# Ordering of PSUM bank reuse between the last slice-weight copies and the attention phase on the tensor engine

A Trainium2 kernel in raw Bass, reviewed for correctness before it was run.

## The reference

~~~python
import numpy as np
import jax
import jax.numpy as jnp
def _softmax(x, axis=-1):
    return jax.nn.softmax(x, axis=axis)
def _gelu(x):
    return jax.nn.gelu(x, approximate=True)
def _silu(x):
    return jax.nn.silu(x)
def _sigmoid(x):
    return jax.nn.sigmoid(x)
def _layernorm(x, axis=-1, eps=1e-05):
    m = jnp.mean(x, axis=axis, keepdims=True)
    v = jnp.var(x, axis=axis, keepdims=True)
    return (x - m) / jnp.sqrt(v + eps)
def _scatter_add(tgt, idx, src, axis=0):
    return tgt.at[idx].add(src)
def _segment_sum(src, seg, n):
    return jax.ops.segment_sum(src, seg, n)
kernel_name = 'mk_gnn_ffn_d1_gnn_r8_f3a2f8'
def setup_inputs(seed: int=0):
    np.random.seed(seed)
    _w = jnp.asarray
    def _rec_inputs():
        import jax
        import jax.numpy as jnp
        _gk = jax.random.key(seed)
        x = -0.0003713 + 1 * jax.random.normal(jax.random.fold_in(_gk, 1), (6250, 256), jnp.float32)
        _s = jax.random.randint(jax.random.fold_in(_gk, 2), (50000,), 0, 6250, jnp.int32)
        _d = jax.random.randint(jax.random.fold_in(_gk, 3), (50000,), 0, 6250, jnp.int32)
        _loop = jnp.arange(6250, dtype=jnp.int32)
        src = jnp.concatenate([_s, _d, _loop])
        dst = jnp.concatenate([_d, _s, _loop])
        _o = jnp.argsort(dst, stable=True)
        src = src[_o]
        dst = dst[_o]
        return (x, src, dst)
    x, src, dst = _rec_inputs()
    def _L0_gnn_setup():
        import jax, jax.numpy as jnp
        import numpy as np
        N = 6250
        E = 100000
        D_IN = 256
        D_H = 512
        D_OUT = 256
        key = jax.random.key(seed)
        ks = jax.random.split(key, 12)
        s = lambda d: 1.0 / np.sqrt(d)
        x = jax.random.normal(ks[0], (N, D_IN), dtype=jnp.float32)
        edge_index = jax.random.randint(ks[1], (2, E), 0, N, dtype=jnp.int64)
        W_rel = jax.random.uniform(ks[2], (D_IN, D_H), jnp.float32, -s(D_IN), s(D_IN))
        b_rel = jax.random.uniform(ks[3], (D_H,), jnp.float32, -s(D_IN), s(D_IN))
        W_root = jax.random.uniform(ks[4], (D_IN, D_H), jnp.float32, -s(D_IN), s(D_IN))
        W_ih = jax.random.uniform(ks[5], (4 * D_H, D_H), jnp.float32, -s(D_H), s(D_H))
        W_hh = jax.random.uniform(ks[6], (4 * D_H, D_H), jnp.float32, -s(D_H), s(D_H))
        b_ih = jax.random.uniform(ks[7], (4 * D_H,), jnp.float32, -s(D_H), s(D_H))
        b_hh = jax.random.uniform(ks[8], (4 * D_H,), jnp.float32, -s(D_H), s(D_H))
        W_fc = jax.random.uniform(ks[9], (D_H, D_OUT), jnp.float32, -s(D_H), s(D_H))
        b_fc = jax.random.uniform(ks[10], (D_OUT,), jnp.float32, -s(D_H), s(D_H))
        return {'x': x, 'edge_index': edge_index, 'W_rel': W_rel, 'b_rel': b_rel, 'W_root': W_root, 'W_ih': W_ih, 'W_hh': W_hh, 'b_ih': b_ih, 'b_hh': b_hh, 'W_fc': W_fc, 'b_fc': b_fc}
    _L0_gnn_all = _L0_gnn_setup()
    _L0_gnn_in = {k: v for k, v in _L0_gnn_all.items() if k in ('W_rel', 'b_rel', 'W_root', 'W_ih', 'W_hh', 'b_ih', 'b_hh', 'W_fc', 'b_fc')}
    del _L0_gnn_all
    def _L0_ffn_setup():
        import jax, jax.numpy as jnp
        import numpy as np
        DIM = 256
        H = 8
        D = 64
        G = 64
        INNER = H * D
        SCALE = D ** (-0.5)
        key = jax.random.key(seed)
        ks = jax.random.split(key, 12)
        B, N = (4, 2048)
        x = jax.random.normal(ks[0], (B, N, DIM), dtype=jnp.float32)
        s = lambda fan_in: 1.0 / np.sqrt(fan_in)
        W_fx = jax.random.normal(ks[1], (DIM, INNER), dtype=jnp.float32) * s(DIM)
        b_fx = jnp.zeros((INNER,), dtype=jnp.float32)
        W_x = jax.random.normal(ks[2], (DIM, INNER), dtype=jnp.float32) * s(DIM)
        b_x = jnp.zeros((INNER,), dtype=jnp.float32)
        A = jax.random.normal(ks[3], (G, D), dtype=jnp.float32)
        Q, _ = jnp.linalg.qr(A.T)
        W_slice = Q[:, :G].astype(jnp.float32)
        b_slice = jnp.zeros((G,), dtype=jnp.float32)
        W_q = jax.random.normal(ks[4], (D, D), dtype=jnp.float32) * s(D)
        W_k = jax.random.normal(ks[5], (D, D), dtype=jnp.float32) * s(D)
        W_v = jax.random.normal(ks[6], (D, D), dtype=jnp.float32) * s(D)
        W_out = jax.random.normal(ks[7], (INNER, DIM), dtype=jnp.float32) * s(INNER)
        b_out = jnp.zeros((DIM,), dtype=jnp.float32)
        temperature = jnp.ones((1, H, 1, 1), dtype=jnp.float32) * 0.5
        return {'x': x, 'W_fx': W_fx, 'b_fx': b_fx, 'W_x': W_x, 'b_x': b_x, 'W_slice': W_slice, 'b_slice': b_slice, 'W_q': W_q, 'W_k': W_k, 'W_v': W_v, 'W_out': W_out, 'b_out': b_out, 'temperature': temperature}
    _L0_ffn_all = _L0_ffn_setup()
    _L0_ffn_in = {k: v for k, v in _L0_ffn_all.items() if k in ('W_fx', 'b_fx', 'W_x', 'b_x', 'W_slice', 'b_slice', 'W_q', 'W_k', 'W_v', 'W_out', 'b_out', 'temperature')}
    del _L0_ffn_all
    return {'x': x, 'src': src, 'dst': dst, 'L0_gnn_W_rel': _L0_gnn_in['W_rel'], 'L0_gnn_b_rel': _L0_gnn_in['b_rel'], 'L0_gnn_W_root': _L0_gnn_in['W_root'], 'L0_gnn_W_ih': _L0_gnn_in['W_ih'], 'L0_gnn_W_hh': _L0_gnn_in['W_hh'], 'L0_gnn_b_ih': _L0_gnn_in['b_ih'], 'L0_gnn_b_hh': _L0_gnn_in['b_hh'], 'L0_gnn_W_fc': _L0_gnn_in['W_fc'], 'L0_gnn_b_fc': _L0_gnn_in['b_fc'], 'L0_ffn_W_fx': _L0_ffn_in['W_fx'], 'L0_ffn_b_fx': _L0_ffn_in['b_fx'], 'L0_ffn_W_x': _L0_ffn_in['W_x'], 'L0_ffn_b_x': _L0_ffn_in['b_x'], 'L0_ffn_W_slice': _L0_ffn_in['W_slice'], 'L0_ffn_b_slice': _L0_ffn_in['b_slice'], 'L0_ffn_W_q': _L0_ffn_in['W_q'], 'L0_ffn_W_k': _L0_ffn_in['W_k'], 'L0_ffn_W_v': _L0_ffn_in['W_v'], 'L0_ffn_W_out': _L0_ffn_in['W_out'], 'L0_ffn_b_out': _L0_ffn_in['b_out'], 'L0_ffn_temperature': _L0_ffn_in['temperature']}
def reference(x, src, dst, L0_gnn_W_rel, L0_gnn_b_rel, L0_gnn_W_root, L0_gnn_W_ih, L0_gnn_W_hh, L0_gnn_b_ih, L0_gnn_b_hh, L0_gnn_W_fc, L0_gnn_b_fc, L0_ffn_W_fx, L0_ffn_b_fx, L0_ffn_W_x, L0_ffn_b_x, L0_ffn_W_slice, L0_ffn_b_slice, L0_ffn_W_q, L0_ffn_W_k, L0_ffn_W_v, L0_ffn_W_out, L0_ffn_b_out, L0_ffn_temperature):
    import jax
    import jax.numpy as jnp
    def _L0_gnn_ref(x, edge_index, W_rel, b_rel, W_root, W_ih, W_hh, b_ih, b_hh, W_fc, b_fc):
        import jax, jax.numpy as jnp
        import numpy as np
        N = 6250
        E = 100000
        D_IN = 256
        D_H = 512
        D_OUT = 256
        src, dst = (edge_index[0], edge_index[1])
        agg = jax.ops.segment_sum(x[src], dst, num_segments=N)
        h = jax.nn.relu(agg @ W_rel + b_rel + x @ W_root)
        gates = h @ W_ih.T + b_ih + b_hh
        i, f, g, o = jnp.split(gates, 4, axis=-1)
        c = jax.nn.sigmoid(i) * jnp.tanh(g)
        h_lstm = jax.nn.sigmoid(o) * jnp.tanh(c)
        return h_lstm @ W_fc + b_fc
    def _L0_ffn_ref(x, W_fx, b_fx, W_x, b_x, W_slice, b_slice, W_q, W_k, W_v, W_out, b_out, temperature):
        import jax, jax.numpy as jnp
        import numpy as np
        DIM = 256
        H = 8
        D = 64
        G = 64
        INNER = H * D
        SCALE = D ** (-0.5)
        B, N, _ = x.shape
        fx_mid = (x @ W_fx + b_fx).reshape(B, N, H, D).transpose(0, 2, 1, 3)
        x_mid = (x @ W_x + b_x).reshape(B, N, H, D).transpose(0, 2, 1, 3)
        temp = jnp.clip(temperature, 0.1, 5.0)
        slice_weights = jax.nn.softmax((x_mid @ W_slice + b_slice) / temp, axis=-1)
        slice_norm = slice_weights.sum(axis=2)
        slice_token = jnp.einsum('bhnc,bhng->bhgc', fx_mid, slice_weights)
        slice_token = slice_token / (slice_norm[..., None] + 1e-05)
        q = slice_token @ W_q
        k = slice_token @ W_k
        v = slice_token @ W_v
        attn = jax.nn.softmax(jnp.einsum('bhgc,bhkc->bhgk', q, k) * SCALE, axis=-1)
        out_slice = jnp.einsum('bhgk,bhkc->bhgc', attn, v)
        out_x = jnp.einsum('bhgc,bhng->bhnc', out_slice, slice_weights)
        out_x = out_x.transpose(0, 2, 1, 3).reshape(B, N, INNER)
        return out_x @ W_out + b_out
    edge_index = jnp.stack([src, dst])
    x = x + _L0_gnn_ref(_layernorm(x, axis=-1), edge_index, L0_gnn_W_rel, L0_gnn_b_rel, L0_gnn_W_root, L0_gnn_W_ih, L0_gnn_W_hh, L0_gnn_b_ih, L0_gnn_b_hh, L0_gnn_W_fc, L0_gnn_b_fc)
    x = x + _L0_ffn_ref(_layernorm(x, axis=-1)[None], L0_ffn_W_fx, L0_ffn_b_fx, L0_ffn_W_x, L0_ffn_b_x, L0_ffn_W_slice, L0_ffn_b_slice, L0_ffn_W_q, L0_ffn_W_k, L0_ffn_W_v, L0_ffn_W_out, L0_ffn_b_out, L0_ffn_temperature)[0]
    return x
_drawn_inputs = setup_inputs
def setup_inputs(seed=0):
    import zlib
    import numpy as np
    out = dict(_drawn_inputs(seed))
    spreads = {'L0_ffn_b_fx': (0.0, 0.1),
     'L0_ffn_b_x': (0.0, 0.8),
     'L0_ffn_b_slice': (0.0, 2.0),
     'L0_ffn_b_out': (0.0, 0.1),
     'L0_ffn_temperature': (0.5, 0.6)}
    factors = {'L0_gnn_b_rel': 8.0,
     'L0_gnn_b_ih': 8.0,
     'L0_gnn_b_hh': 8.0,
     'L0_ffn_W_x': 8.0,
     'L0_ffn_W_slice': 8.0,
     'L0_ffn_W_q': 8.0,
     'L0_ffn_W_k': 8.0}
    for name, (base, spread) in spreads.items():
        noise = np.random.default_rng([zlib.crc32(name.encode()), seed]).standard_normal(out[name].shape)
        drawn = base * np.exp(spread * noise) if base else spread * noise
        out[name] = jnp.asarray(drawn.astype(out[name].dtype))
    for name, factor in factors.items():
        out[name] = (out[name] * factor).astype(out[name].dtype)
    return out
~~~

## The kernel before

This version failed with a data race:

~~~text
PsumBankConflict: PSUM bank conflict (core 0): PE WRITE(ps) and the earlier Activation READ(ps) both use PSUM bank 2, partitions 0-31, and nothing orders them: the earlier instruction is Activation instruction #1088 and engine PE is only synchronized with Activation instructions through #1087. Two engines may not access one 2048-byte PSUM bank within the same 32-partition quadrant at the same time, reads included and whether or not their bytes overlap (here partitions 0-127 on Activation and 0-63 on PE): the bank is one single-ported RAM per partition and the hardware does not arbitrate. On trn2 the NEFF runs to completion and NRT reports TRAINIUM_NC_ERROR_TYPE_PSUM_COLLISION (NRT_EXEC_COMPLETED_WITH_ERR, code 1004), a colliding read can return corrupted data and a colliding Activation or DVE write is mostly dropped; measured for every pairing of a PE write, an Activation read or write and a DVE read or write in one block, clean across quadrants and across banks. Order the two with a semaphore wait, or put them on different banks. (neuron-cc's scheduler fences such pairs, in a pass concourse does not run; Tile serializes the accesses to each PSUM bank.)
Prior Instruction I-1816 : ACT Activation wait:S[swt_mm]>=49 out=[dt.float32@swt_set:[[1000, 128], [1, 500]]] in=[dt.float32@ps_set+1024:[[4096, 128], [128, 4], [1, 125]], 0, 1, 0] func=ActivationFunctionType.Copy  update:S[swt_done]++1
[cut]
~~~

Parts that the change does not touch are left out, as marked.

~~~python
from contextlib import ExitStack
import concourse.bass as bass
from concourse import mybir
F32 = mybir.dt.float32
F32R = mybir.dt.float32r
F16 = mybir.dt.float16
I32 = mybir.dt.int32
ALU = mybir.AluOpType
ACT = mybir.ActivationFunctionType
AX = mybir.AxisListType
ds = bass.ds
P = 128
EPS = 1e-5
def build_program(nc, a, out):
    N, C = a["x"].shape
    (E,) = a["src"].shape
    HID = a["W_rel"].shape[1]
    G = a["W_slice"].shape[1]
    D = a["W_slice"].shape[0]
    H = a["temperature"].shape[1]
    HG = H * G
    WN = 125
    NW = N // WN
    NP = NW // 2
    CH = 18
    HALF = CH // 2
    LANDS = ((0, 1, 2), (3, 4, 5), (6, 7, 8))
    LAND = 48
    LISTS = (64, 48)
    CAP = CH * P
    MIX = 3
    OWN0 = CH - MIX
    OWN1 = 17
    SLOTS = OWN0 + MIX + OWN1
    HOT1 = MIX + OWN1
    LOW0 = OWN0 * P
    PCAP = SLOTS * P
    ROUNDS = -(-E // CAP)
    GW = 5
    NG = NW // GW
    EP = max(E + 2 * CAP, ROUNDS * CAP)
    ER = E // WN
    NOWHERE = 8191
    KT = HID // P
    CT = C // P
    GATES = (0, 2, 3)
    MT = 3 * KT
    SCALE = float(D) ** -0.5
    FB = 4
    FN = NP // FB
    assert NG * GW == NW
    assert NP == FB * FN + 1
    assert NW * WN == N and 2 * NP == NW and ER * WN == E and N <= NOWHERE
    RP = N // P
    LR = 4
    NCH = RP // LR
    REST = N - RP * P
    assert NCH * LR == RP
    with ExitStack() as ctx:
        def sb(name, shape, dt=F32):
            return ctx.enter_context(nc.sbuf_tensor(name, shape, dt))
        def sem(name):
            return ctx.enter_context(nc.semaphore(name))
        def dram(name, shape, dt):
            return nc.dram_tensor(name, shape, dt).ap()
# ... lines 66 to 69 left out
        res = dram("res", [N, C], F32)
        swt_d = dram("swt_d", [NP, P, 2 * KT * WN], F32)
        wih_h = sb("wih_h", [P, KT, MT, P], F32R)
        wih_l = sb("wih_l", [P, KT, MT, P], F32R)
# ... lines 74 to 175 left out
        ps = ctx.enter_context(nc.psum_tensor("ps", [P, 8, 512], F32))
        SUM_A, SUM_B, XA, XX, HA, HB, TOK = 0, 1, 2, 3, 4, 5, 6
# ... lines 178 to 215 left out
        lg_mm, lg_sub, lg_exp, sm_step, sw_done, norm_add, sw_hi, sw_lo = (
            sem(n) for n in ("lg_mm", "lg_sub", "lg_exp", "sm_step", "sw_done", "norm_add", "sw_hi", "sw_lo"))
        swt_mm, swt_done, swt_st, tok_mm = sem("swt_mm"), sem("swt_done"), sem("swt_st"), sem("tok_mm")
        ld_att, att_pe, att_v, att_a = sem("ld_att"), sem("att_pe"), sem("att_v"), sem("att_a")
        f_in = [sem(f"f_in{k}") for k in range(FB)]
# ... lines 221 to 228 left out
        V_TKS, V_TOKENS, V_TOKT, V_QK, ATT_SUB, V_ATT, V_V, V_ATTT, V_OST, V_VLO = 1, 7, 8, 10, 12, 15, 16, 17, 18, 20
        PE_V = 9
# ... lines 231 to 233 left out
        PARTS = ((0, 112), (112, WN))
# ... lines 235 to 238 left out
        def turns(turn):
            turn(0, True, False, False, True)
            turn(1, True, True, False, True)
            turn(2, True, True, True, True)
            return (3, NP - 1)
        def last_turns(turn):
            turn(NP - 1, True, True, True, False)
            turn(NP, False, True, True, False)
            turn(NP + 1, False, False, True, False)
        def three(eng, dst, wh, wl, xh, xl, first, last):
            eng.matmul(dst, wh, xh, start=first, stop=False)
# ... lines 250 to 252 left out
        def _(sp):
# ... lines 254 to 344 left out
            def load_attention():
                sp.wait_ge(sum_done[1], NP)
                sp.dma_start(wfx, a["W_fx"].rearrange("(k p) n -> p k n", p=P)).then_inc(ld_att, 16)
                sp.dma_start(wout, a["W_out"].rearrange("(h p) n -> p h n", p=D)).then_inc(ld_att, 16)
# ... lines 349 to 351 left out
            def turn(t, gather, gnn, ffn, ahead):
                if isinstance(t, int) and t == NP:
                    load_attention()
                if gather:
# ... lines 356 to 396 left out
            last_turns(turn)
            sp.wait_ge(res_st, 32 * NP)
            sp.wait_ge(swt_st, 16 * NP)
            def f_load(n, k):
                p = FB * n + k
# ... lines 402 to 407 left out
                for u, v in PARTS:
                    sp.dma_start(fres[k][u:v], pair_rows(res, p, C)[u:v]).then_inc(f_res[k], 16)
            sp.wait_ge(cell_out, KT * NP)
            sp.wait_ge(hl_lo, 2 * NP)
            sp.wait_ge(x2t_mm, NP)
            sp.wait_ge(x2_lo, NP)
            for k in range(FB):
                f_load(0, k)
# ... lines 416 to 430 left out
        NCONST = 8
# ... lines 432 to 440 left out
        def _(pool):
# ... lines 442 to 501 left out
            gathers(0)
            with pool.Fori(1, NP) as p:
                gathers(p)
        @block.scalar
        def _(act):
# ... lines 507 to 584 left out
            def copy_swt(p, e):
                act.wait_ge(swt_mm, 2 * p + e + 1)
                act.activation(swt[:, e, :, :], bank_valid(XA + e), ACT.Copy).then_inc(swt_done, 1)
            def high_hl(p, q):
                if q == 0:
# ... lines 590 to 592 left out
            def turn(t, gather, gnn, ffn, ahead):
# ... lines 594 to 629 left out
                if ffn:
                    p = t - 2
                    copy_swt(p, 1)
                    act.wait_ge(swt_done, 2 * p + 2)
                    act.dma_start(swt_d[ds(p, 1)].rearrange("a p n -> p (a n)"),
                                  swt[:, :, :, :].rearrange("p e j n -> p (e j n)")).then_inc(swt_st, 16)
# ... lines 636 to 639 left out
            def f_high(n, k):
                act.wait_ge(f_in[k], 16 * n + 16)
                act.wait_ge(f_mm[k], n + 1)
                act.activation(fsw_h[k], fsw[k], ACT.Copy).then_inc(f_hi[k], 1)
            act.wait_ge(tok_mm, NP)
            for k in range(FB):
                f_high(0, k)
# ... lines 647 to 666 left out
        def _(pe):
# ... lines 668 to 695 left out
            pe.transpose(ps[0:1, 1, 64:64 + NW + 1], col[0:NW + 1, 3:4], ident[0:NW + 1, 0:NW + 1]).then_inc(plan_pe, 1)
            pe.wait_ge(plan_done, 2)
            general = pe.value_load(flag_i[0:1, 0:1], min_val=0, max_val=1)
            with pe.If(general):
                pe.sem_inc(gen_mm, 2)
                pe.wait_ge(wxs_c, 3)
                with pe.Fori(0, NG) as g:
                    pe.wait_ge(gen_sum, g * GW + 1)
                    for b in gen_bank:
                        pe.matmul(ps[:, b, :], zeros[:, 0:P], zeros, start=True, stop=False)
                    with pe.Fori(0, ROUNDS) as r:
                        n = g * ROUNDS + r
                        for i, b in enumerate(gen_bank):
                            pe.wait_ge(gen_hot, n * GW + i + 1)
                            if i == 0:
                                for k in range(3):
                                    pe.wait_ge(gen_rows[k], n * (16 * CH // 3) + 16 * CH // 3)
                            for j in range(CH):
                                last = pe.matmul(ps[0:WN, b, :], oneh[:, i % 2 * CH + j, 0:WN], ring[:, j, :],
                                                 start=False, stop=False, skip_group_check=True)
                            last.then_inc(gen_mm, 1)
                    for b in gen_bank:
                        last = pe.matmul(ps[:, b, :], zeros[:, 0:P], zeros, start=False, stop=True)
                    last.then_inc(gen_zero, 1)
            for n in range(MT):
                s = n % (MT // 2)
                pe.wait_ge(ld_wih, 16 * (MT // 2) * (1 + n // (MT // 2)))
                if n < 2:
                    pe.wait_ge(wxs_c, 3)
                else:
                    pe.wait_ge(wprep_h, n)
                    pe.wait_ge(wprep_l, n)
                for k in range(KT):
                    last = pe.transpose(ps[:, XA + n % 2, k * P:(k + 1) * P], raw[:, s * HID + k * P:s * HID + (k + 1) * P],
                                        ident[:, :])
                last.then_inc(wprep_t, 1)
            def sums_of(p, e, k):
                if k == 0:
                    pe.wait_ge(hot_done[e], p + 1)
                if e and k == 0:
                    for m in range(MIX):
                        pe.matmul(ps[0:WN, SUM_B, :], oneh[:, CH + m, 0:WN], ring[:, OWN0 + m, :],
                                  start=(m == 0), stop=False)
                for q in range(3):
                    pe.wait_ge(rows_in[e][k][q], landed(e, k, q) * p + landed(e, k, q))
                    for j in in_group(e, k, q):
                        hot = CH + MIX + j if e else j
                        last = pe.matmul(ps[0:WN, SUM_A + e, :], oneh[:, hot, 0:WN], ring[:, e * CH + j, :],
                                         start=(hot == 0), stop=(hot in (CH - 1, CH + HOT1 - 1)))
                last.then_inc(half_used[e] if k == 0 else sum_done[e], 1)
            def transpose_x(p, swt_before):
                for e in range(2):
                    pe.wait_ge(agg_done[e], p + 1)
                pe.wait_ge(xn_in, 32 * p + 32)
                if swt_before is not None:
                    after(pe, swt_done, swt_before)
                for e in range(2):
                    for q in range(2):
                        for hh in range(CT):
                            pe.transpose(xx16[:, hh, q, e * P:e * P + WN],
                                         xn16[0:WN, e, q * C + hh * P:q * C + (hh + 1) * P], ident16[0:WN, 0:WN])
                    for hh in range(CT):
                        last = pe.transpose(ps[:, XA, hh * 256 + e * P:hh * 256 + e * P + WN],
                                            agg[0:WN, e, hh * P:(hh + 1) * P], ident[0:WN, 0:WN])
                last.then_inc(xt_done, 1)
            def graph_layer(p):
                pe.wait_ge(xsplit_a, 5 * p + 5)
                pe.wait_ge(xsplit_v, p + 1)
                after(pe, gate_act, MT * p)
                for m in range(KT):
                    dst = ps[:, HA + m // 2, (m % 2) * 256:(m % 2) * 256 + 256]
                    for k in range(2 * CT):
                        xh, xl = ((at_h, at_l), (xt_h, xt_l))[k // CT]
                        last = three(pe, dst, w1_h[:, k, m * P:(m + 1) * P], w1_l[:, k, m * P:(m + 1) * P],
                                     xh[:, k % CT, :], xl[:, k % CT, :], k == 0, k == 2 * CT - 1)
                    if m % 2:
                        last.then_inc(h_mm, 1)
            def transpose_x2(p):
                pe.wait_ge(x2_norm, 2 * p + 2)
                for e in range(2):
                    for hh in range(CT):
                        last = pe.transpose(ps[:, XX, hh * 256 + e * P:hh * 256 + e * P + WN],
                                            x2[0:WN, e, hh * P:(hh + 1) * P], ident[0:WN, 0:WN])
                last.then_inc(x2t_mm, 1)
            def logits(p):
                pe.wait_ge(x2t_hi, p + 1)
                pe.wait_ge(x2t_lo, p + 1)
                for e in range(2):
                    for hh in range(CT):
                        dst = ps[0:WN, XA + e, :]
                        c = slice(e * P, e * P + WN)
                        last = three(pe, dst, x2t_h[:, hh, c], x2t_l[:, hh, c], wxs_h[:, hh, :], wxs_l[:, hh, :],
                                     hh == 0, hh == CT - 1)
                    last.then_inc(lg_mm, 1)
            def cell_gates(p, n0, n1):
                if n0 == 0:
                    pe.wait_ge(h_hi, 2 * p + 2)
                    pe.wait_ge(h_lo, 2 * p + 2)
                for n in range(n0, n1):
                    s = n % 4
                    if n >= 4 and n % 2 == 0:
                        pe.wait_ge(gate_act, MT * p + n - 2)
                    dst = ps[:, HA + s // 2, (s % 2) * 256:(s % 2) * 256 + 256]
                    for k in range(KT):
                        last = three(pe, dst, wih_h[:, k, n, :], wih_l[:, k, n, :], h_h[:, k, :], h_l[:, k, :],
                                     k == 0, k == KT - 1)
                    if n % 2:
                        last.then_inc(gate_mm, 1)
            def token_sums(p):
                pe.wait_ge(sw_done, p + 1)
                for e in range(2):
                    for j in range(KT):
                        last = pe.transpose(ps[:, XA + e, j * P:j * P + WN], sw[0:WN, e, j * P:(j + 1) * P], ident[0:WN, 0:WN])
                    last.then_inc(swt_mm, 1)
                if isinstance(p, int) and p == NP - 1:
                    spin(SUM_A, 10)
                pe.wait_ge(x2_hi, p + 1)
                pe.wait_ge(x2_lo, p + 1)
                pe.wait_ge(sw_hi, p + 1)
                pe.wait_ge(sw_lo, p + 1)
                for hh in range(CT):
                    for e in range(2):
                        c = slice(hh * P, (hh + 1) * P)
                        for i, (wx, s) in enumerate(((x2_h, sw_h), (x2_h, sw_l), (x2_l, sw_h))):
                            end = isinstance(p, int) and p == NP - 1 and e == 1 and i == 2
                            last = pe.matmul(ps[:, TOK + hh, :], wx[0:WN, e, c], s[0:WN, e, :], start=False, stop=end,
                                             skip_group_check=not end)
                last.then_inc(tok_mm, 1)
            def out_layer(p, sums_before):
                pe.wait_ge(hl_hi, 2 * p + 2)
                pe.wait_ge(hl_lo, 2 * p + 2)
                pe.wait_ge(agg_done[1], sums_before)
                for e in range(2):
                    for k in range(KT):
                        c = slice(e * P, e * P + WN)
                        last = three(pe, ps[0:WN, SUM_B, e * C:(e + 1) * C], hl_h[:, k, c], hl_l[:, k, c],
                                     wfc_h[:, k, :], wfc_l[:, k, :], k == 0, k == KT - 1)
                last.then_inc(y_mm, 1)
            def spin(bank, n):
                for _ in range(n):
                    pe.matmul(ps[:, bank, 0:2 * P], w1_h[:, 0, 0:P], at_h[:, 0, :], start=True, stop=True,
                              skip_group_check=True)
            def turn(t, gather, gnn, ffn, ahead):
                if gnn:
                    transpose_x(t - 1, 2 * (t - 2) if ffn else None)
                if ffn:
                    out_layer(t - 2, t if gnn else NP)
                if gnn:
                    graph_layer(t - 1)
                if gather:
                    sums_of(t, 0, 0)
                if ffn:
                    if not gnn:
                        spin(SUM_A, 30)
                    transpose_x2(t - 2)
                if gnn:
                    if isinstance(t, int) and t == 1:
                        pe.wait_ge(wprep_h, MT + 2)
                        pe.wait_ge(wprep_l, MT + 2)
                    cell_gates(t - 1, 0, 4)
                if gather:
                    sums_of(t, 0, 1)
                if ffn:
                    if not gnn:
                        spin(SUM_A, 11)
                    logits(t - 2)
                if gnn:
                    cell_gates(t - 1, 4, 8)
                if gather:
                    if ffn:
                        pe.wait_ge(x2_step, 3 * (t - 2) + 2)
                    sums_of(t, 1, 0)
                if gnn:
                    cell_gates(t - 1, 8, MT)
                if gather:
                    sums_of(t, 1, 1)
                if ffn:
                    if not gnn:
                        spin(SUM_A, 56)
                    token_sums(t - 2)
            lo, hi = turns(turn)
            with pe.Fori(lo, hi) as t:
                turn(t, True, True, True, True)
            last_turns(turn)
            for k in range(FB):
                pe.sem_inc(f_mm[k], 1)
            pe.wait_ge(norm_add, 2 * NP)
            for h in range(H):
                last = pe.matmul(ps[0:G, 0, h:h + 1], norm[0:WN, h * G:(h + 1) * G], ones[0:WN, 0:1], start=True, stop=True)
            last.then_inc(att_pe, 1)
            spin(HB, 25)
            pe.wait_ge(ld_att, 16 * 6)
            pe.wait_ge(att_v, V_TKS)
            for h in range(H):
                c = slice(h * G, (h + 1) * G)
                for ct in range(CT):
                    last = pe.matmul(ps[0:G, 1, c], tks[:, ct, c], wfx[:, ct, c], start=(ct == 0), stop=(ct == CT - 1))
            last.then_inc(att_pe, 1)
            spin(TOK + 1, 8)
            pe.wait_ge(att_v, V_TOKENS)
            for h in range(H):
                c = slice(h * G, (h + 1) * G)
                last = pe.transpose(ps[0:G, 2, c], tokens[:, c], ident[0:G, 0:G])
            last.then_inc(att_pe, 1)
            spin(TOK + 1, 4)
            pe.wait_ge(att_v, V_TOKT)
            pe.matmul(ps[0:D, 3, :], wqkv[:, 0, :], tokt[:, :], start=True, stop=True)
            pe.matmul(ps[0:D, 4, :], wqkv[:, 1, :], tokt[:, :], start=True, stop=True).then_inc(att_pe, 1)
            for h in range(H):
                c = slice(h * G, (h + 1) * G)
                last = pe.matmul(ps[0:G, 5, c], tokt[:, c], wqkv[:, 2, :], start=True, stop=True)
            last.then_inc(att_pe, 1)
            spin(TOK + 1, 4)
            pe.wait_ge(att_v, V_QK)
            for h in range(H):
                c = slice(h * G, (h + 1) * G)
                last = pe.matmul(ps[0:G, 0, c], qt[:, c], kt[:, c], start=True, stop=True)
            last.then_inc(att_pe, 1)
            spin(TOK + 1, 28)
            pe.wait_ge(att_v, V_ATT)
            for h in range(H):
                c = slice(h * G, (h + 1) * G)
                last = pe.transpose(ps[0:G, 1, c], att[:, c], ident[0:G, 0:G])
            last.then_inc(att_pe, 1)
            spin(TOK + 1, 6)
            pe.wait_ge(att_v, V_ATTT)
            for h in range(H):
                c = slice(h * G, (h + 1) * G)
                last = pe.matmul(ps[0:D, 2, c], vv[:, c], attt[:, c], start=True, stop=True)
            last.then_inc(att_pe, 1)
            spin(TOK + 1, 8)
            pe.wait_ge(att_v, V_OST)
            for h in range(H):
                u, j = (h % 2) * G, h // 2
                dst = ps[u:u + G, 3 + j // 2, (j % 2) * C:(j % 2) * C + C]
                last = pe.matmul(dst, ost[:, h * G:(h + 1) * G], wout[:, h, :], start=True, stop=(h > 0),
                                 skip_group_check=True)
                if h == 0:
                    pe.matmul(dst, ident[0:G, 0:G], bout[0:G, :], start=False, stop=True, skip_group_check=True)
            last.then_inc(att_pe, 1)
            spin(TOK + 1, 16)
            pe.wait_ge(att_a, 3)
            pe.wait_ge(att_v, V_VLO)
            def f_mul(n, k):
                pe.wait_ge(f_hi[k], n + 1)
                pe.wait_ge(f_lo[k], n + 1)
                pe.wait_ge(f_out[k], n + 1)
                sh, sl = (x[k].rearrange("p (e j n) -> p e j n", e=2, j=KT) for x in (fsw_h, fsw_l))
                for e in range(2):
                    for j in range(KT):
                        last = three(pe, ps[0:WN, f_bank[k], e * C:(e + 1) * C], sh[:, e, j, :], sl[:, e, j, :],
                                     v_h[:, j, :], v_l[:, j, :], j == 0, j == KT - 1)
                last.then_inc(f_mm[k], 1)
            with pe.Fori(0, FN) as n:
                for k in range(FB):
                    f_mul(n, k)
            f_mul(FN, 0)
        @block.vector
        def _(dve):
            steps = [0]
            def link(ins):
                steps[0] += 1
                ins.then_inc(dve_step, 1)
                dve.wait_ge(dve_step, steps[0])
            dve.wait_ge(consts, NCONST)
            dve.tensor_copy(ident16[:, :], ident[:, :]).then_inc(w_ready, 1)
            def ln_stats(k):
                n, rows = (P, LR) if k < NCH else (REST, 1)
                q = k % 2
                dve.wait_ge(ln_in[k % 3], 16 * (k // 3 + 1))
                for r in range(rows):
                    steps[0] += 1
                    dve.bn_stats(stats[0:n, q, r, :], lx[k % 3][0:n, r, :]).then_inc(dve_step, 1)
                dve.wait_ge(dve_step, steps[0])
                for r in range(rows):
                    last = dve.bn_aggr(mv[0:n, q, r, :], stats[0:n, q, r, :])
                last.then_inc(ln_var, 1)
            def ln_scale(k):
                n, rows = (P, LR) if k < NCH else (REST, 1)
                q = k % 2
                dve.wait_ge(ln_sd, k + 1)
                link(dve.reciprocal(rstd[0:n, q, 0:rows], sd[0:n, q, 0:rows]))
                dve.scalar_tensor_tensor(out=nmr[0:n, q, 0:rows], in0=mv[0:n, q, 0:rows, 0], scalar=-1.0,
                                         in1=rstd[0:n, q, 0:rows], op0=ALU.mult, op1=ALU.mult).then_inc(ln_rstd, 1)
            def plan_a():
                dve.wait_ge(ld_tab, 32)
                link(dve.tensor_copy(edge_f[0:WN, 0:1], edge_i[0:WN, 0:1]))
                dve.tensor_scalar(pick[0:WN, 0:NW + 1], wbase[0:WN, 0:NW + 1], edge_f[0:WN, 0:1], None,
                                  ALU.is_gt).then_inc(plan_v, 1)
                link(dve.tensor_tensor(edge_le[0:WN, :], edge_i[0:WN, 0:ER], edge_i[0:WN, 1:ER + 1], ALU.is_le))
                dve.tensor_reduce(col[0:WN, 0:1], edge_le[0:WN, :], AX.X, ALU.add).then_inc(plan_v, 1)
            def plan_b():
                dve.wait_ge(plan_pe, 1)
                link(dve.tensor_scalar(col[0:NW + 1, 1:2], ps[0:NW + 1, 0, 0:1], 1.0, 0.0, ALU.subtract, ALU.max))
                dve.tensor_copy(coli[0:NW + 1, :], col[0:NW + 1, 1:2]).then_inc(plan_v, 1)
            def plan_c():
                dve.wait_ge(ld_rows, 16)
                link(dve.tensor_scalar(edge_le[0:NW + 1, :], edge_i[0:NW + 1, 0:ER], col[0:NW + 1, 7:8], None, ALU.is_lt))
                link(dve.tensor_reduce(col[0:NW + 1, 2:3], edge_le[0:NW + 1, :], AX.X, ALU.add))
                dve.scalar_tensor_tensor(out=col[0:NW + 1, 3:4], in0=col[0:NW + 1, 1:2], scalar=float(ER),
                                         in1=col[0:NW + 1, 2:3], op0=ALU.mult, op1=ALU.add).then_inc(plan_v, 1)
            def plan_d():
                dve.wait_ge(plan_pe, 2)
                link(dve.tensor_copy(row[:, 0, 0:NW + 1], ps[0:1, 1, 64:64 + NW + 1]))
                link(dve.tensor_tensor(row[:, 1, 0:NW], row[:, 0, 1:NW + 1], row[:, 0, 0:NW], ALU.subtract))
                even = row[:, 1, 0:NW].rearrange("p (w e) -> p w e", e=2)[:, :, 0]
                starts = row[:, 0, 0:NW + 2].rearrange("p (w e) -> p w e", e=2)[:, :, 0]
                link(dve.tensor_tensor(row[:, 3, 0:NP], starts[:, 1:NP + 1], starts[:, 0:NP], ALU.subtract))
                link(dve.tensor_reduce(row[:, 2, 0:1], even, AX.X, ALU.max))
                link(dve.tensor_reduce(row[:, 2, 4:5], even, AX.X, ALU.min))
                link(dve.tensor_reduce(row[:, 2, 5:6], row[:, 3, 0:NP], AX.X, ALU.max))
                link(dve.tensor_scalar(row[:, 2, 1:2], row[:, 2, 0:1], float(CAP), None, ALU.is_gt))
                link(dve.tensor_scalar(row[:, 2, 6:7], row[:, 2, 4:5], float(LOW0), None, ALU.is_lt))
                link(dve.tensor_scalar(row[:, 2, 7:8], row[:, 2, 5:6], float(PCAP), None, ALU.is_gt))
                link(dve.tensor_tensor(row[:, 2, 6:7], row[:, 2, 6:7], row[:, 2, 7:8], ALU.max))
                link(dve.tensor_tensor(row[:, 2, 1:2], row[:, 2, 1:2], row[:, 2, 6:7], ALU.max))
                link(dve.tensor_scalar(row[:, 2, 2:3], ps[0:1, 1, 0:1], float(E), None, ALU.is_lt))
                link(dve.tensor_tensor(row[:, 2, 3:4], row[:, 2, 1:2], row[:, 2, 2:3], ALU.max))
                dve.tensor_copy(flag_i[:, :], row[:, 2, 3:4]).then_inc(plan_done, 1)
                link(dve.tensor_scalar(row[:, 3, 0:NW], row[:, 0, 0:NW], -1.0, float(E), ALU.mult, ALU.add))
                link(dve.tensor_scalar(row[:, 4, 0:NW], row[:, 3, 0:NW], row[:, 2, 3:4], None, ALU.mult))
                dve.tensor_tensor(base_i[:, 0:NW], row[:, 0, 0:NW], row[:, 4, 0:NW], ALU.add).then_inc(plan_done, 1)
            def bias_rows():
                dve.wait_ge(ld_small, 16 * (1 + 6 + 1 + 3 + 1 + 2))
                link(dve.tensor_scalar(rtemp[:, :], temp8[:, :], 0.1, 5.0, ALU.max, ALU.min))
                link(dve.reciprocal(rtemp[:, :], rtemp[:, :]))
                for g in range(3):
                    link(dve.tensor_tensor(bgate[:, :, g], braw[:, 0, g, :], braw[:, 1, g, :], ALU.add))
                for g in (0, 2):
                    link(dve.tensor_scalar(bgate[:, :, g], bgate[:, :, g], 0.5, None, ALU.mult))
                link(dve.tensor_copy(bxb, bxc.unsqueeze(2).to_broadcast([P, KT, P])))
                dve.wait_ge(wxt_t, 1)
                wx4 = wxt.rearrange("p a b -> p (a b)").rearrange("p (c n) -> p c n", c=CT)
                dve.tensor_copy(wx4, ps[:, XA:XA + 2, :]).then_inc(wxt_c, 2)
            def slice_weights():
                dve.wait_ge(wxs_m, 1)
                for ct in range(CT):
                    dve.tensor_tensor(sw[:, ct, :].rearrange("p (h g) -> p h g", g=G),
                                      ps[:, HA + ct, :].rearrange("p (h g) -> p h g", g=G),
                                      rtemp[:, :].unsqueeze(2).to_broadcast([P, H, G]), ALU.mult).then_inc(wxs_c, 1)
                b3 = biasx[:, :].rearrange("p (h g) -> p h g", g=G)
                link(dve.tensor_tensor(b3, ps[:, XA, :].rearrange("p (h g) -> p h g", g=G),
                                       bsl.unsqueeze(1).to_broadcast([P, H, G]), ALU.add))
                dve.tensor_tensor(b3, b3, rtemp[:, :].unsqueeze(2).to_broadcast([P, H, G]), ALU.mult).then_inc(wxs_c, 1)
                dve.wait_ge(wprep_h, 1)
                dve.wait_ge(wxs_c, 2)
                dve.tensor_tensor(wxs_l[:, :, :], sw[:, :, :], wxs_h[:, :, :].bitcast(F32), ALU.subtract).then_inc(wprep_l, 1)
            ln_stats(0)
            for k in range(NCH + 1):
                ln_scale(k)
                if k < NCH:
                    ln_stats(k + 1)
                if k % 2:
                    ln_low(dve, k - 1)
                if k == 1:
                    plan_a()
                if k == 3:
                    plan_b()
                if k == 6:
                    bias_rows()
                if k == 8:
                    plan_c()
                if k == 10:
                    plan_d()
            ln_low(dve, NCH - 1)
            ln_low(dve, NCH)
            dve.wait_ge(w1_free, 1)
            dve.tensor_tensor(w1_l[:, :, :], raw[:, 0:4 * HID].rearrange("p (k n) -> p k n", n=HID),
                              w1_h[:, :, :].bitcast(F32), ALU.subtract).then_inc(w1_free, 1)
            slice_weights()
            general = dve.value_load(flag_i[0:1, 0:1], min_val=0, max_val=1)
            def one_hots(first, n, idx, base, rel_sem, rel_n, hot_sem):
                dve.tensor_scalar(rel[:, first:first + n], didx[:, idx:idx + n], base, None, ALU.subtract).then_inc(rel_sem, 1)
                dve.wait_ge(rel_sem, rel_n)
                for j in range(first, first + n):
                    last = dve.tensor_scalar(oneh[:, j, 0:WN], iota[:, 0:WN], rel[:, j:j + 1], None, ALU.is_equal)
                last.then_inc(hot_sem, 1)
            with dve.If(general):
                dve.sem_inc(gen_sum, 1)
                with dve.Fori(0, NG) as g:
                    with dve.Fori(0, ROUNDS) as r:
                        n = g * ROUNDS + r
                        for i in range(GW):
                            if i == 0:
                                dve.wait_ge(gen_idx, n * 32 + 32)
                            if i != 1:
                                dve.wait_ge(gen_mm, n * GW + max(i + 1, 2))
                            one_hots(i % 2 * CH, CH, 0, wbase[:, ds(g * GW + i, 1)], gen_rel, n * GW + i + 1, gen_hot)
                    dve.wait_ge(gen_zero, g + 1)
                    for i, b in enumerate(gen_bank):
                        dve.wait_ge(gen_st, (g * GW + i) * 16 + 16)
                        dve.tensor_copy(agg[0:WN, 1, :], ps[0:WN, b, 0:C]).then_inc(gen_high, 1)
                        dve.wait_ge(gen_high, g * GW + i + 1)
                        dve.tensor_tensor(agg[0:WN, 0, :], agg[0:WN, 1, :], ps[0:WN, b, C:2 * C],
                                          ALU.add).then_inc(gen_sum, 1)
            def hots(p, e):
                dve.wait_ge(idx_in[e], LISTS[e] * p + LISTS[e])
                after(dve, sum_done[e], p)
                first, n = (CH, HOT1) if e else (0, CH)
                one_hots(first, n, first, wbase[:, ds(2 * p + e, 1)], rel_done[e], p + 1, hot_done[e])
            def add_halves(p, e):
# ... lines 1097 to 1270 left out
            def spread(x):
                return x.unsqueeze(2).to_broadcast([G, H, D])
            dve.wait_ge(tok_mm, NP)
            dve.wait_ge(sum_done[1], NP)
            step(dve.tensor_copy(tks, ps[:, TOK:TOK + 2, :]))
            assert count[0] == V_TKS
# ... lines 1277 to 1333 left out
_INS = ["x", "src", "dst", "W_rel", "b_rel", "W_root", "W_ih", "b_ih", "b_hh", "W_fc", "b_fc",
        "W_fx", "b_fx", "W_x", "b_x", "W_slice", "b_slice", "W_q", "W_k", "W_v", "W_out", "b_out", "temperature"]
_GNN = ("W_rel", "b_rel", "W_root", "W_ih", "b_ih", "b_hh", "W_fc", "b_fc")
def kernel(**inputs):
# ... lines 1338 to 1342 left out
    for name in _INS:
# ... lines 1344 to 1346 left out
        args[name] = nc.dram_tensor(f"in_{name}", v.shape, mybir.dt.from_np(v.dtype), kind="ExternalInput").ap()
    out = nc.dram_tensor("out_x", inputs["x"].shape, F32, kind="ExternalOutput").ap()
# ... lines 1349 to 1352 left out
~~~

## The change

After the last window pair, the tensor engine runs a short attention over slice tokens and reuses the PSUM banks that held the transposed slice weights. The change makes it wait for the scalar engine's copies of those weights, `swt_done` at `2 * NP`, before it transposes the normalised tokens into bank 2. The same wait also covers bank 3, which the next step overwrites with the query projection.

~~~diff
--- before.py
+++ after.py
@@ -892,8 +892,9 @@
                     last = pe.matmul(ps[0:G, 1, c], tks[:, ct, c], wfx[:, ct, c], start=(ct == 0), stop=(ct == CT - 1))
             last.then_inc(att_pe, 1)
             spin(TOK + 1, 8)
             pe.wait_ge(att_v, V_TOKENS)
+            pe.wait_ge(swt_done, 2 * NP)
             for h in range(H):
                 c = slice(h * G, (h + 1) * G)
                 last = pe.transpose(ps[0:G, 2, c], tokens[:, c], ident[0:G, 0:G])
             last.then_inc(att_pe, 1)
~~~

## The check

The check is the build for the chip, then a run in the instruction-level simulator with its race detector on. The run must end, and the outputs must be finite and agree with the reference within bounds. The ways it can end:

A. it passes
B. a data race: two accesses to the same memory (SBUF, PSUM or DRAM) that nothing orders, a PSUM bank conflict among them
C. a semaphore race: a wait that different increments can meet, or an increment or clear that is not ordered with a wait and can change what the wait sees
D. deadlock or hang: instructions wait on each other for ever, whether the build finds the cycle, the simulator stops, or the run times out
E. NaN or inf turns up in an output or on the way
F. wrong values: finite, but they differ from the reference by more than the check allows
G. a read of memory that was never written or still holds another tile's data, or an access out of bounds
H. the build refuses the kernel: no space, an operand or instruction that the hardware rules do not allow, or a check of the builder such as low-precision accumulation
I. the chip stops the program with an error

## The review, before the run

**The reported conflict.** `N` = 6250 and `WN` = 125 give `NW` = 50 and `NP` = 25. The tool names an ACT read at `ps+1024`, which is bank 2 (`XA`), behind `swt_mm >= 49`. That is `copy_swt(24, 0)`, since 2·24+0+1 = 49. The PE write covers partitions 0-63 of bank 2, which matches `pe.transpose(ps[0:G, 2, c], tokens[:, c], ...)` with G = 64. The new wait stands directly before that loop.

**Count.** `copy_swt` adds one to `swt_done` for each (p, e). Both copies run on ACT: the tool message shows e = 0 there, and the code shows `copy_swt(p, 1)`. The total is 2·25 = 50, so `2 * NP` is reached only by the final copy. ACT itself waits for the same value before its store (`act.wait_ge(swt_done, 2 * p + 2)`, p = 24). A wait for 49 would have freed only bank 2; 50 frees bank 3 as well.

**Deadlock.** `copy_swt(24, e)` needs `swt_mm` at 49 and 50, which PE posts in `token_sums(24)`, before the tail. ACT reaches the copies in turn `NP + 1`, ahead of `act.wait_ge(tok_mm, NP)` and its final phase. `f_high(0, k)` needs `f_mm[k] >= 1`, and PE's `sem_inc` gives it before the new wait. No cycle is visible.

**Semaphore race.** The only visible producer of `swt_done` is ACT, in program order. Nothing clears it in the code shown. The earlier use in `transpose_x` has smaller thresholds.

**Banks in the rest of the tail.**
- Bank 3, `ps[0:D, 3, :]`: its last ACT reader is `copy_swt(24, 1)`, the increment to 50. Earlier readers of logits and x2 transposes lie behind `sw_done`, `x2t_hi` and `x2t_lo`.
- Banks 4 and 5: the last gate reads precede the cell output, which PE awaits through `hl_hi` and `hl_lo` at 50. This also covers `spin(HB, 25)`.
- Banks 6 and 7: DVE copies the token sums to `tks`. PE waits for `V_TKS` before the first `spin(TOK + 1, 8)`.
- Banks 0 and 1, first use in the tail: these precede the reported write on PE, and the detector had passed them.
- Second uses (bank 0 after `V_QK`, bank 1 after `V_ATT`, bank 2 after `V_ATTT`, banks 3 and 4 after `V_OST`): each waits for a later step of the same DVE chain than the copy that reads the old contents. `att_pe` reaches 9, which equals `PE_V`.
- Final V: PE waits for `att_a` 3 and `V_VLO` before `f_mul`.

**Turn NP+1.** `transpose_x` does not run there, so its `swt_done` wait is absent while `transpose_x2(24)` and `logits(24)` reuse banks 3 and 2. Those writes precede the reported one in PE order and were not flagged, so the `x2_norm` chain appears to cover `copy_swt(23, *)`.

**SBUF and DRAM.** SP waits for `res_st` at 32·25 and `swt_st` at 16·25 before reloading from DRAM. It also waits for `cell_out`, `hl_lo`, `x2t_mm` and `x2_lo`, which suggests the final-phase buffers overlay earlier ones. ACT waits for `tok_mm` before writing `fsw_h`. The tail's `spin` reads `w1_h` and `at_h`; nothing visible writes them there, though the allocations are cut.

**Numerics, shapes and build.** The change adds only a wait. High/low products, fp32 PSUM output and bank-sized outputs are untouched. In the final V matmul, each later `start=True` goes to another column range or quadrant, and only head 0 accumulates; it does so after head 1 has not yet been issued, so its bits still stand. Consecutive PE waits are already common here.

**Least trust.** The final phase, `f_load` / `f_high` / `f_mul` with its overlaid buffers and `f_bank`, deserves the least. The earlier run stopped before much of it was exercised, and half of its code is not shown.

Chances: A 79%, B 10%, C 1%, D 2%, E 1%, F 4%, G 1%, H 1%, I 1%.

Forecast: A

## The result

The version passed the check. It also gave the right result on a Trainium2 chip.

## Why

**Which write collided.** The earlier run named an ACT read at `ps_set+1024`, which is bank 2, behind `swt_mm >= 49`. `copy_swt` waits for `2 * p + e + 1`, and with `NP` = 25 the value 49 is p = 24, e = 0. The PE write covered partitions 0-63.

The writes to bank 2 inside the turns cover 125 or 128 partitions: `ps[0:WN, XA + e, :]`, or a full `ps[:, XA ...]`. So the writer is in the tail. The first tail write to bank 2 is `pe.transpose(ps[0:G, 2, c], tokens[:, c], ...)`. The PE instruction's own line is cut from the message, but the version that differs only by a wait before that loop passes.

**Why nothing ordered it before.** In the steady loop, `transpose_x` carries the guard: `after(pe, swt_done, swt_before)`. Its last call is in turn `NP`, with 2·(25−2) = 46. The last `token_sums` comes in turn `NP + 1`, which has no `transpose_x`.

The tail's visible waits before the transposes are `norm_add`, `ld_att` and `att_v`. The message shows that they left PE synchronised with ACT only through #1087, while the copy was #1088.

**What orders it now.** `pe.wait_ge(swt_done, 2 * NP)` asks for 50. Each of the 25 pairs gives two increments, each attached to the copy by `.then_inc(swt_done, 1)`. So 50 means that both copies of pair 24 have finished, from bank 2 and from bank 3. Bank 3 matters next: `pe.matmul(ps[0:D, 3, :], wqkv[:, 0, :], ...)`. The tool counts ACT progress as "through" an instruction number, so every earlier ACT read is covered as well.

**Why the wait is met.** In PE order, `token_sums(24)` stands before the tail and posts `swt_mm` 49 and 50. The copies need no more from PE than that in the lines shown. ACT waits for the same 50 itself before it stores `swt`. The passing run confirms that 50 is reached.

**Slips that would break it (none run).**
- A threshold of 49 would be met while one copy of pair 24 is still open. With the copies in the order e = 0, e = 1, that is the read of bank 3, and no other wait of PE on ACT is visible before the bank 3 matmul, though the DVE steps behind `att_v` are left out.
- A threshold of 51 would never be met, since there are only 50 increments.
- The wait placed after the transposes would leave the reported pair unordered.
- The wait placed before `token_sums(24)` would hang. PE would wait for copies that themselves wait for `swt_mm` 49 and 50, which PE posts only later.

**The other risky places.** In turn `NP + 1`, `transpose_x2(24)` and `logits(24)` rewrite banks 3 and 2 after the copies of pair 23 without a `swt_done` wait of their own on PE. The pass shows that some chain orders them; it may run through `x2_norm` or `hl_hi`, whose producers are left out.

Bank 7 is safe for `spin(TOK + 1, 8)`, because `pe.wait_ge(att_v, V_TKS)` follows the DVE copy of `ps[:, TOK:TOK + 2, :]`. In the output projection, head 0's bias matmul with `start=False` comes right after head 0's own start. No other `start=True` in that bank and quadrant falls between them.

**Not settled.** The evidence does not show which chain covers the later reuse of banks 0 to 4, or how the final-phase buffers share memory. It also does not show whether the `general` branch was taken. The pass covers the path that these inputs took.

## On a chip

This version also gave the right result on a Trainium2 chip, so for these inputs that question is closed. As for the state a chip starts with: `token_sums` issues every matmul into `ps[:, TOK + hh, :]` with `start=False`, and the Trainium skill's PSUM — Partial Sum Buffer page says that the written-bits persist from whatever kernel ran before, so the group relies on an opening start or zeroing among the lines left out.

## The review in hindsight

The forecast was right. The deciding step was the count: 49 identified as `copy_swt(24, 0)`, partitions 0-63 matched to the token transposes, and 50 shown to be reachable and to free both banks ("A wait for 49 would have freed only bank 2; 50 frees bank 3 as well"). The deadlock check, placing `token_sums(24)` before the tail in PE order, closed the main risk of an added wait.

Two real flaws remain. "each waits for a later step of the same DVE chain than the copy that reads the old contents" is stated as checked, yet the DVE lines that do those reads are left out; it was an inference from the names `V_QK`, `V_ATT` and the rest. And the sentence on the final V matmul is garbled: head 0 accumulates before head 2 is issued, the next start in bank 3 on partitions 0-63, which is what keeps its bits standing; head 1 writes partitions 64-127, other quadrants, and could not clear them.

For banks 4 and 5 the review relied on `hl_hi` and `hl_lo`. The new wait also covers ACT's earlier reads there for the matmuls that stand behind it, but `spin(HB, 25)` writes bank 5 before the new wait, so that write rests on earlier waits, such as the review's chain.

## What to carry to other kernels

When a loop's buffer reuse is guarded by a wait at the head of the next trip, check the code after the loop: the last trip has no successor to carry the guard, and a tail that reuses the same PSUM banks needs a wait of its own or another chain that can be named. Set the threshold to the increment of the last read that the wait must cover (here the full count), check the other engines' readers of the tail's banks separately, and check that the waiting engine has already issued everything the producer needs. Order PSUM reuse by bank and 32-partition quadrant, reads included, as the Trainium skill's PSUM — Partial Sum Buffer page states.
